# A change to a kernel

A Trainium2 kernel in raw Bass. Each change is traced through the code before it is run; then its result is given, and at the end why.

## The inputs

From the reference program:

~~~python
kernel_name = 'mk_adj_preln_d4_adj_r2_7f5823'
~~~

The reference program's inputs, by name, type and shape:

~~~text
x: float32 [4096, 128]
adj: float32 [4096, 4096]
L0_gnn_weight: float32 [128, 128]
L0_gnn_bias: float32 [128]
L1_gnn_beta: float32 [1]
L2_gnn_W: float32 [128, 128]
L2_gnn_b: float32 [128]
L3_gnn_kernels: float32 [2, 128, 64]
L3_gnn_att_kernels: float32 [2, 128]
~~~

## The kernel

This version passes the check below. Parts that the changes do not touch are left out, as marked.

~~~python
from contextlib import ExitStack
import concourse.bass as bass
from concourse import mybir
P = 128
F = 128
N = 4096
T = N // P
HEADS = 2
FH = F // HEADS
NB = 512
J = N // NB
GRID = P // HEADS
CHUNK = 4
# ... lines 14 to 20 stand in the diff
TINY = 1e-18
F32_MIN = -3.4028234663852886e38
F32_MAX = 3.4028234663852886e38
ALU = mybir.AluOpType
# ... lines 25 to 30 stand in the diff
U8 = mybir.dt.uint8
AX_X = mybir.AxisListType.X
RMAX = bass.bass_isa.ReduceOp.max
RADD = bass.bass_isa.ReduceOp.add
class Tally:
    def __init__(self, sem):
        self.sem, self.n = sem, 0
    def up(self, ins):
        ins.then_inc(self.sem, 1)
        self.n = self.n + 1
        return ins
    def wait(self, eng):
        eng.wait_ge(self.sem, self.n)
class looped:
    def __init__(self, eng, count, *tallies):
        self.eng, self.count, self.tallies = eng, count, tallies
    def __enter__(self):
        self.cm = self.eng.Fori(0, self.count)
        i = self.cm.__enter__()
        self.base = [t.n for t, _ in self.tallies]
        for (t, per), b in zip(self.tallies, self.base):
            t.n = i * per + b
        return i
    def __exit__(self, *exc):
        r = self.cm.__exit__(*exc)
        for (t, per), b in zip(self.tallies, self.base):
            t.n = b + self.count * per
        return r
def build(nc, x, adj_t, w0, b0, beta, w2t, b2, k3, att, out):
    with ExitStack() as ctx:
        def sb(name, shape, dt):
            return ctx.enter_context(nc.sbuf_tensor(name, shape, dt))
        sems = {}
        def sem(name):
            if name not in sems:
# ... lines 66 to 83 stand in the diff
        ring0 = view(41088, 8192, F32).rearrange("p (b c) -> p b c", c=NB)
        STAGES, TQ, NQ = 4, 4, 256
        stage = view(49408, 16384, F32).rearrange("p (s t n) -> p s t n", s=STAGES, n=NQ)
        key_diag = view(41088, 8192, BF16).rearrange("p (t k) -> p t k", k=P)
        slots = view(65792, 512, F32).rearrange("p (b k) -> p b k", b=2)
        keys = view(25728, 4096, F32).rearrange("p (i k) -> p i k", k=KEEP)
        tmp = [view(b, 4096, I32) for b in (0, 4096)]
        tri = view(8192, 512, F32)
        flag = view(8704, 128, F32)
        cnt = view(8832, 128, F32)
        seen = view(8960, 128, F32)
# ... lines 95 to 107 stand in the diff
        tp = view(32768, 16384, F32).rearrange("p (t f) -> p t f", f=F)
        dt_ = view(32768, 16384, F32)
        hp = view(32768, 16640, F32).rearrange("p (t c) -> p t c", c=130)
        gs2 = view(32768, 24704, BF16).rearrange("p (t c) -> p t c", c=SPLIT_W)
# ... lines 112 to 118 stand in the diff
        steps = view(23296, 256, F32).rearrange("p (i h) -> p i h", h=HEADS)
        parts = view(23552, 512, F32)
        rest = view(24064, 512, F32)
# ... lines 122 to 124 left out
        RING = 5
        work3 = [view(b, 4096, F32).rearrange("p (h n) -> p h n", h=HEADS)
                 for b in (16384, 20480, 24576, 28672, 69888)]
# ... lines 128 to 136 stand in the diff
        stats = small[:, 0:192].rearrange("p (i c) -> p i c", c=6)
        mv = small[:, 192:256].rearrange("p (i c) -> p i c", c=2)
        rstd = small[:, 256:288]
        degs = small[:, 288:320]
        degp = small[:, 320:352]
        none = small[:, 352:384]
        normp = small[:, 384:416]
        neg_eps_inv = rstd
        misc = small[:, 416:512]
        eps_col = misc[:, 0:1]
        beta_col = misc[:, 1:2]
        nbeta = misc[:, 2:3]
        rowmax = misc[:, 3:4]
        rinv = misc[:, 4:8]
        zero_col = misc[:, 8:9]
        rowmax2 = misc[:, 27:28]
        trange = misc[:, 9:17]
        tstep = misc[:, 17:19]
        tmin = misc[:, 19:21]
        rinv2 = misc[:, 21:25]
# ... lines 157 to 167 stand in the diff
        zmax = rest[:, 0:HEADS * T].rearrange("p (h i) -> p h i", h=HEADS)
        theta = b2s[:].rearrange("p (h k) -> p h k", h=HEADS)
        cp = view(32768, 16640, F32).rearrange("p (t h c) -> p t h c", h=HEADS, c=FH + 1)
        ps = ctx.enter_context(nc.psum_tensor("ps", [P, 8, NB], F32))
# ... lines 172 to 174 left out
        def spread(a, t, k=1):
# ... lines 176 to 178 left out
            return v[:, bass.ds(t, k), :].rearrange("f o p -> f (o p)")
        def spread4(a, g):
            return a.rearrange("f (p t) -> f t p", t=T)[:, bass.ds(g * 4, 4), :]
        def sums1(b, s):
# ... lines 183 to 189 stand in the diff
            eng.sem_inc(sem("waits_passed"), 1)
        def tile(a, i):
            return a[:, bass.ds(i, 1), :].rearrange("p o f -> p (o f)")
        def col(a, i):
            return a[:, bass.ds(i, 1)]
        def blk(a, j, w=NB):
            return a[:, bass.ds(j * w, w)]
# ... lines 197 to 205 stand in the diff
                for q in range(QT):
                    sp.wait_ge(sem("cast"), b * QT + q + 1)
                    sp.dma_start(stage[:, q % STAGES], adj_spread[:, q * TQ:(q + 1) * TQ, bass.ds(b * NQ, NQ)]
                                 ).then_inc(sem(f"adj_in{q % STAGES}"), 16)
            sp.wait_ge(sem("agg0_used"), 2 + T)
            with nc.allow_non_contiguous_dma(reason="one word per node, once"):
                sp.dma_start(deg_dram.rearrange("(i q) -> q i", q=P), degs).then_inc(sem("deg_out"), 16)
            sp.wait_ge(sem("deg_out"), 16)
            sp.dma_start(degp, deg_dram.rearrange("(p t) -> p t", p=P)).then_inc(sem("deg_in"), 16)
            for u in range(2):
                sp.wait_ge(sem(f"v_stored{u}"), 16 * (T // 2))
# ... lines 217 to 226 stand in the diff
            sp.wait_ge(sem("rowt"), 1)
            sp.dma_start(rows_dram.rearrange("r a h (i q) -> (a h i) r q", q=P), rowt).then_inc(sem("rows_out"), 16)
            sp.wait_ge(sem("rows_out"), 16)
            sp.wait_ge(sem("ones"), 4)
            for h in range(HEADS):
                sp.dma_start(moving[32 * h:32 * h + 3, :], rows_dram[:, 0, h, :]).then_inc(sem("rank_in"), 16)
                sp.dma_start(fixed[32 * h + 3:32 * h + 6, :], rows_dram[:, 1, h, :]).then_inc(sem("rank_in"), 16)
            sp.wait_ge(sem("x3"), 1)
            sp.dma_start(out_rows, xr).then_inc(sem("out_stored"), 16)
            sp.wait_ge(sem("out_stored"), 16)
        def moments(dve, c, src, tiles):
            c.wait(dve)
            for i in tiles:
                c.up(nc.vector.bn_stats(tile(stats, i), tile(src, i)))
        def dve_front(dve, c, tag, src, ring):
# ... lines 242 to 249 left out
            with dve.Fori(0, J // 2) as g2:
                for u in range(2):
                    dve.wait_ge(sem("yt" + tag), g2 * 2 + u + 1)
                    for k in range(4):
                        i = g2 * 8 + u * 4 + k
                        ins = nc.vector.tensor_scalar(ring[:, u, k * F:(k + 1) * F], tile(src, i),
                                                      tile(mv, i)[:, 0:1], col(rstd, i), ALU.subtract, ALU.mult)
                    ins.then_inc(sem("y" + tag), 1)
        def pe_front(pe, tag, ring):
            pe.sem_inc(sem("yt" + tag), 2)
# ... lines 260 to 266 left out
        def act_front(act, tag, dst):
            act.sem_inc(sem("ht" + tag), 2)
            act.wait_ge(sem("var" + tag), 1)
            nc.scalar.activation(rstd, mv[:, :, 1], ACT.Sqrt, bias=eps_col).then_inc(sem("std" + tag), 1)
            with act.Fori(0, J // 2) as g2:
                for u in range(2):
                    act.wait_ge(sem("yt" + tag), g2 * 2 + u + 3)
                    nc.scalar.activation(blk(dst, g2 * 2 + u), ps[:, u, :], ACT.Relu).then_inc(sem("ht" + tag), 1)
        def pe_features(pe, tag, h, w):
            pe.wait_ge(sem("ht" + tag), 2 + J)
            for g2 in range(J // 2):
                for u in range(2):
                    pe.wait_ge(sem("g_read" + tag), g2 * 2 + u + 1)
                    for k in range(4):
                        ins = nc.tensor.matmul(ps[:, 2 + u, k * F:(k + 1) * F], spread(h, g2 * 8 + u * 4 + k), w,
                                               start=True, stop=True)
                    ins.then_inc(sem("g" + tag), 1)
        def act_features(act, tag, ring, dst, scale):
            act.wait_ge(sem("y" + tag), J)
            act.sem_inc(sem("g_read" + tag), 2)
# ... lines 287 to 301 left out
        def dve_features(dve, c, tag, ring, dst):
            dve.sem_inc(sem("part3" + tag), 2)
            dve.wait_ge(sem("y" + tag), J)
            c.up(nc.vector.memset(dst[:, :, 3 * F], 1.0))
            with looped(dve, J // 2, (c, 4)) as g2:
                for u in range(2):
                    r = ring[:, u].rearrange("p (k f) -> p k f", f=F)
                    d = [dst[:, bass.ds(g2 * 8 + u * 4, 4), s * F:(s + 1) * F] for s in range(3)]
                    dve.wait_ge(sem("part1" + tag), g2 * 2 + u + 1)
                    c.up(nc.vector.tensor_tensor(r, r, d[0], ALU.subtract))
# ... lines 312 to 314 left out
                    nc.vector.tensor_tensor(d[2], r, d[1], ALU.subtract).then_inc(sem("part3" + tag), 1)
            c.wait(dve)
            dve.wait_ge(sem("part3" + tag), 2 + J)
            nc.vector.memset(zero_col, 0.0).then_inc(sem("split" + tag), 1)
        def pe_aggregate(pe, i, u, tag, src, width, credit_wait):
            pe.wait_ge(sem("agg" + tag + "_used"), credit_wait)
            for t in range(T):
                ins = nc.tensor.matmul(ps[:, u, 0:width], adj8[:, t, i * P:(i + 1) * P], src[:, t, 0:width],
# ... lines 323 to 325 left out
        def _(pool):
            nc.gpsimd.memset(ident[:], 0.0).then_inc(sem("id0"), 1)
            nc.gpsimd.iota(grid[:], [[1, GRID]], base=0, channel_multiplier=0,
                           allow_small_or_imprecise_dtypes=True).then_inc(sem("id0"), 1)
            pool.wait_ge(sem("id0"), 2)
            nc.gpsimd.affine_select(out=ident[:], in_=ident[:], compare_op=ALU.not_equal, fill=1.0, base=0,
                                    pattern=[[-1, P]], channel_multiplier=1).then_inc(sem("ident"), 1)
            nc.gpsimd.iota(key_col, [[0, 1]], base=P, channel_multiplier=1,
                           allow_small_or_imprecise_dtypes=True).then_inc(sem("key_col"), 1)
            with pool.Fori(0, T // 2) as b:
                for u in range(2):
                    pool.wait_ge(sem("v"), b * 2 + u + 1)
                    pool.dma_start(table[bass.ds((b * 2 + u) * P, P), :], vring[:, u, :]
                                   ).then_inc(sem(f"v_stored{u}"), 16)
            pool.wait_ge(sem("agg0"), T)
# ... lines 341 to 380 stand in the diff
                for t in range(T):
                    pool.wait_ge(sem("pv1"), j * T + t + 1)
                    nc.gpsimd.tensor_scalar(work[:, t % 4, :], inv_bc[:, j * NB:(j + 1) * NB], neg_eps_inv[:, t:t + 1], 1.0,
                                            ALU.mult, ALU.add).then_inc(sem("den1"), 1)
# ... lines 385 to 391 left out
            nc.gpsimd.partition_all_reduce(trange[:, 4:8], trange[:, 0:4], P, RMAX).then_inc(sem("trange_all"), 1)
        @block.scalar
        def _(act):
            act.sem_inc(sem("cast"), STAGES)
# ... lines 396 to 401 left out
            act_front(act, "0", ht0)
            act_features(act, "0", ring0, gs, None)
            casts0(QT // 2, QT)
            with act.Fori(1, QB) as b:
                for q in range(QT):
                    act.wait_ge(sem(f"adj_in{q % STAGES}"), b * (16 * (QT // STAGES)) + 16 * (q // STAGES) + 16)
                    nc.scalar.activation(adj_u8[:, q * TQ:(q + 1) * TQ, bass.ds(b * NQ, NQ)], stage[:, q % STAGES],
                                         ACT.Copy, scale=ONE8).then_inc(sem("cast"), 1)
            act.sem_inc(sem("vt"), 2)
            with act.Fori(0, J // 2) as g2:
                for u in range(2):
                    act.wait_ge(sem("vt_ps"), g2 * 2 + u + 1)
# ... lines 414 to 420 stand in the diff
                    act.wait_ge(sem("mask"), r * 2 + 2)
                    nc.scalar.activation(column[:], adj_u8[:, :, bass.ds(n, 1)].rearrange("p t o -> p (t o)"),
                                         ACT.Copy, scale=1.0 / ONE8).then_inc(sem("column"), 1)
            act_front(act, "1", ht)
            act.sem_inc(sem("hp"), 2)
            with act.Fori(0, J // 2) as g2:
                for u in range(2):
                    act.wait_ge(sem("hp_ps"), g2 * 2 + u + 1)
                    nc.scalar.activation(hp[:, bass.ds(g2 * 8 + u * 4, 4), 0:F],
# ... lines 430 to 433 left out
            act.sem_inc(sem("inv_bc"), 2)
            with act.Fori(0, J // 2) as g2:
# ... lines 436 to 441 left out
            with act.Fori(0, J) as j:
                with act.Fori(0, T // 4) as tt:
# ... lines 444 to 454 left out
            act.sem_inc(sem("cp"), 2)
            with act.Fori(0, T // 4) as g2:
                for u in range(2):
                    t0 = g2 * 4 + u * 2
                    act.wait_ge(sem("cp_ps"), g2 * 2 + u + 1)
                    src = ps[:, 2 + u, 0:2 * (F + 2)].rearrange("p (k f) -> p k f", f=F + 2)
# ... lines 461 to 494 left out
        @block.tensor
        def _(pe):
# ... lines 497 to 503 stand in the diff
                    if i % (NQ // P) == 0:
                        pe.wait_ge(sem("cast"), i // (NQ // P) * QT + STAGES + QT)
# ... lines 506 to 513 left out
            for i in range(T):
                for k in range(CHUNKS):
                    if i * CHUNKS + k >= 4:
                        pe.wait_ge(sem("ranked"), i * CHUNKS + k - 3)
# ... lines 518 to 520 left out
                                               key_diag[:, tt, :], start=True, stop=True)
                    ins.then_inc(sem("key_ps"), 1)
# ... lines 523 to 530 stand in the diff
                for u in range(2):
                    pe.wait_ge(sem("vt"), g2 * 2 + u + 1)
                    for k in range(4):
# ... lines 534 to 543 stand in the diff
                    for half in range(2):
                        pe.wait_ge(sem("mask_used"), r * 2 + half + 1)
                        for t in range(T // 2):
                            tt = half * (T // 2) + t
                            ins = nc.tensor.matmul(ps[:, 4 * half + t // 4, (t % 4) * P:(t % 4 + 1) * P],
                                                   column[:, tt:tt + 1].to_broadcast([P, P]), ident_bf[:],
                                                   start=True, stop=True)
                        ins.then_inc(sem("mask"), 1)
            pe.wait_ge(sem("pooled"), 1)
            for g2 in range(J // 2):
                for u in range(2):
                    pe.wait_ge(sem("x0"), g2 * 2 + u + 1)
                    for k in range(4):
                        ins = nc.tensor.transpose(ps[:, u, k * P:(k + 1) * P], blk(dt_, g2 * 8 + u * 4 + k, P), ident[:])
# ... lines 558 to 560 left out
            for g2 in range(J // 2):
                for u in range(2):
                    pe.wait_ge(sem("hp"), g2 * 2 + u + 1)
                    for k in range(4):
                        ins = nc.tensor.transpose(ps[:, 2 + u, k * F:(k + 1) * F], spread(ht, g2 * 8 + u * 4 + k), ident[:])
                    ins.then_inc(sem("hp_ps"), 1)
            pe.wait_ge(sem("inv"), 1)
            for g in range(J):
                pe.wait_ge(sem("inv_bc"), g + 1)
                for k in range(4):
                    ins = nc.tensor.matmul(ps[:, g % 2, k * P:(k + 1) * P],
                                           normp[:, g * 4 + k:g * 4 + k + 1].to_broadcast([P, P]), ident[:],
# ... lines 573 to 576 left out
            pe.sem_inc(sem("pv1"), 4)
# ... lines 578 to 623 left out
            for g in range(J):
# ... lines 625 to 631 left out
                ins.then_inc(sem("cnt"), 1)
# ... lines 633 to 672 left out
        def _(dve):
            c = Tally(sem("dve_chain"))
            c.up(nc.vector.memset(zero_col, 0.0))
            dve.wait_ge(sem("ident"), 1)
            c.up(nc.vector.tensor_copy(ident_bf[:], ident[:]))
# ... lines 678 to 683 left out
            for t in range(T):
                ins = nc.vector.tensor_scalar(key_diag[:, t, :], ident[:], key_col, float(2 ** t), ALU.mult, ALU.mult)
            ins.then_inc(sem("key_diag"), 1)
            dve.wait_ge(sem("w_in"), 16 * 6)
            dve.sem_inc(sem("agg0_used"), 2)
            m = Tally(sem("match_chain"))
            def add0(i, u, stored, step):
                v = vring[:, u, :]
                if step == 0:
                    dve.wait_ge(sem("agg0"), i + 1)
                    if stored is not None:
                        dve.wait_ge(sem(f"v_stored{u}"), stored)
                    c.up(nc.vector.tensor_reduce(v, ps[:, u, 0:3 * F].rearrange("p (s f) -> p f s", s=3), AX_X, ALU.add))
# ... lines 697 to 703 stand in the diff
            def keep(i, u, k):
                if k == 0:
                    wait_reg(dve, sem("ranked"), i * CHUNKS + CHUNKS)
                if k == 2 * (KEEP // 8) - 1:
# ... lines 708 to 717 left out
            def rank0(i, u, stored, first=False):
                for k in range(CHUNKS):
                    wait_reg(dve, sem("key_ps"), i * CHUNKS + k + 1)
                    nc.vector.max(slots[:, u, k * 8:(k + 1) * 8], ps[:, 4 + k % 4, :]).then_inc(sem("ranked"), 1)
# ... lines 722 to 727 left out
            with looped(dve, T // 2 - 1, (c, 4), (m, 4 * (KEEP // 8))) as b:
                rank0(b * 2 + 2, 0, b * 16 + 16)
                rank0(b * 2 + 3, 1, b * 16 + 16)
            for k in range(2 * (KEEP // 8)):
# ... lines 732 to 734 left out
            c.up(nc.vector.tensor_scalar(none, degs, 0.0, F32_MIN, ALU.is_equal, ALU.mult))
            allk = keys.rearrange("p i k -> p (i k)")
            f0 = tmp[0].bitcast(F32)
            c.wait(dve)
            c.up(nc.vector.tensor_scalar(f0, allk, 0.0, None, ALU.is_gt))
            c.wait(dve)
# ... lines 741 to 842 stand in the diff
                    dve.wait_ge(sem("pooled_ps"), g2 * 2 + u + 1)
                    four = pooled[:, bass.ds(g2 * 8 + u * 4, 4), :].rearrange("p k f -> p (k f)")
                    nc.vector.tensor_tensor(four, four, ps[:, u, :], ALU.max).then_inc(sem("x0"), 1)
                    dve.wait_ge(sem("x0"), g2 * 2 + u + 3)
                    for k in range(4):
                        i = g2 * 8 + u * 4 + k
                        ins = nc.vector.scalar_tensor_tensor(tile(xr, i), tile(pooled, i), col(none, i),
                                                             tile(xr, i), ALU.add, ALU.add)
# ... lines 851 to 856 left out
            for t in range(T):
                c.wait(dve)
                c.up(nc.vector.tensor_tensor_reduce(work[:, 3, 0:F], hp[:, t, 0:F], hp[:, t, 0:F], 1.0, 0.0,
                                                    ALU.mult, ALU.add, normp[:, t:t + 1]))
            c.wait(dve)
            nc.vector.memset(zero_col, 0.0).then_inc(sem("sumsq"), 1)
            c.up(nc.vector.tensor_scalar(nbeta, beta_col, -1.0, None, ALU.mult))
# ... lines 864 to 870 left out
            nc.vector.tensor_scalar(neg_eps_inv, normp, -COS_EPS, None, ALU.mult).then_inc(sem("neg_eps_inv"), 1)
            nc.vector.memset(zero_col, 0.0).then_inc(sem("inv"), 1)
            with dve.Fori(0, J // 2) as g2:
                for u in range(2):
                    dve.wait_ge(sem("inv_bc"), g2 * 2 + u + 3)
                    four = spread4(ht, g2 * 2 + u)
                    nc.vector.tensor_tensor(four, four, spread4(inv_bc, g2 * 2 + u), ALU.mult).then_inc(sem("unit"), 1)
            dve.sem_inc(sem("cos1"), 4)
            dve.sem_inc(sem("x1b"), 2)
            def four_tiles(j, tt):
                def cosines(u):
# ... lines 882 to 885 left out
                    nc.vector.tensor_tensor(w, w, ps[:, u, :], ALU.mult).then_inc(sem("cos1"), 1)
                def masked(u):
                    w = work[:, u, :]
                    dve.wait_ge(sem("exp1"), j * T + tt * 4 + u + 1)
                    nc.vector.tensor_tensor(w, w, adj_u8[:, bass.ds(tt * 4 + u, 1), bass.ds(j * NB, NB)].rearrange(
                        "p o n -> p (o n)"), ALU.mult).then_inc(sem("prob1"), 1)
# ... lines 892 to 930 left out
            nc.vector.memset(zero_col, 0.0).then_inc(sem("deg1"), 1)
# ... lines 932 to 936 left out
            nc.vector.memset(zero_col, 0.0).then_inc(sem("deg_inv"), 1)
# ... lines 938 to 949 left out
            nc.vector.memset(zero_col, 0.0).then_inc(sem("att"), 1)
            dve.sem_inc(sem("agg2_used"), 2)
# ... lines 952 to 974 left out
            nc.vector.tensor_scalar(trange[:, 2:4], trange[:, 2:4], -1.0, None, ALU.mult).then_inc(sem("trange"), 1)
# ... lines 976 to 992 left out
            nc.vector.memset(zero_col, 0.0).then_inc(sem("ind"), 1)
            for g in range(J):
                dve.wait_ge(sem("cnt"), g + 1)
# ... lines 996 to 998 left out
                nc.vector.tensor_reduce(steps[:, 4 * g:4 * g + 4, :], reach.rearrange("p (i h k) -> p i h k", i=4, h=HEADS),
                                        AX_X, ALU.add).then_inc(sem("reach"), 1)
# ... lines 1001 to 1027 left out
            def masked3(g):
# ... lines 1029 to 1031 left out
                nc.vector.scalar_tensor_tensor(w, w, F32_MAX, adj8[:, t:t + 1, j * NB:(j + 1) * NB].to_broadcast(
                    [P, HEADS, NB]), ALU.min, ALU.mult).then_inc(sem("prob3"), 1)
# ... lines 1034 to 1056 left out
            nc.vector.memset(zero_col, 0.0).then_inc(sem("x3"), 1)
# ... lines 1058 to 1081 left out
~~~

## The check

Each version is built for the chip and then run in the instruction-level simulator with its race detector on. The run must end, and the outputs must be finite and agree with the reference within bounds. A version can fail by a data race, a semaphore race, a deadlock, NaN or inf, wrong values, a read of memory that it has not written, or a refusal by the build. The simulator fills memory that was never written with NaN and refuses most reads of bytes that still belong to an earlier tile.

## Change 1, to the kernel above

~~~diff
--- before.py
+++ after.py
@@ -14,7 +14,12 @@
 CHUNKS = T // CHUNK
 KEEP = 32
 KEY0 = 134 * P
-GATHERS = 4
+HEAD = 8
+GROUPS = ((0, HEAD, T), (T - HEAD, 0, HEAD))
+CLASSES = KEEP // 2 + 2
+ROW = KEEP // 2 + 1
+SLOTS = 8
+BODY = 16
 ROOM = 60.0
 LN_EPS = 1e-5
 COS_EPS = 1e-7
@@ -25,6 +30,7 @@
 ACT = mybir.ActivationFunctionType
 F32 = mybir.dt.float32
 BF16 = mybir.dt.bfloat16
+I16 = mybir.dt.int16
 FP8 = mybir.dt.float8e4
 I32 = mybir.dt.int32
 U32 = mybir.dt.uint32
@@ -66,18 +72,20 @@
                 sems[name] = ctx.enter_context(nc.semaphore(name))
             return sems[name]
         rows_dram = nc.dram_tensor("score_rows", (3, 2, HEADS, N), BF16).ap()
-        list_dram = nc.dram_tensor("dense_rows", (2 * N, 1), I32).ap()
+        list_dram = nc.dram_tensor("sorted_lists", (N, ROW), I32).ap()
+        pool_dram = nc.dram_tensor("pooled_rows", (N, F), F32).ap()
         table = nc.dram_tensor("v_table", (N + 1, F), F32).ap()
         deg_dram = nc.dram_tensor("deg_rows", (N,), F32).ap()
         adj8 = sb("adj8", [P, T, N], FP8)
         ONE8 = 56.0
         adj_u8 = adj8[:].bitcast(U8)
-        arena = sb("arena", [P, 73984 // 4], F32)
+        arena = sb("arena", [P, 74000 // 4], F32)
         def view(at, nbytes, dt):
             v = arena[:, at // 4:(at + nbytes) // 4]
             return v if dt == F32 else v.bitcast(dt)
         SPLIT_W = 3 * F + 2
         CP_W = HEADS * (FH + 1)
+        HB = 4 * NB
         x0 = view(0, 16384, F32).rearrange("p (i f) -> p i f", f=F)
         ht0 = view(24704, 16384, F32)
         gs = view(0, 24704, BF16).rearrange("p (t c) -> p t c", c=SPLIT_W)
@@ -95,13 +103,26 @@
         pos = view(9088, 128, I32)
         posf = view(9216, 128, F32)
         ids = view(9344, 128, I32)
-        scan = view(9472, 512, F32).rearrange("p (b w i) -> p b w i", b=2, w=2)
-        tile_max = view(9984, 256, F32).rearrange("p (w i) -> p w i", w=2)
+        turns = view(9472, 128, I32)
+        order = view(9600, 128, F32)
+        ends = view(9728, 128, F32)
+        top = view(9856, 128, F32)
+        word_id = view(9984, 128, F32)
+        last = view(10112, 4, F32)
+        rows_out = view(10240, T * ROW * 4, I32).rearrange("p (i w) -> p i w", w=ROW)
+        turn_of = view(12416, 2048, F32)
+        passed = view(14464, 1024, BF16)
+        CELLS = CLASSES * T
+        spot = [CLASSES * g0 for g0, _, _ in GROUPS] + [CELLS]
+        member = view(16384, CELLS * 4, F32)
+        place = view(18688, CELLS * 4, F32)
         LIST_END = 16
         rows_list = view(0, 16384, I32)[0:1, :]
         pooled = view(16384, 16384, F32).rearrange("p (i f) -> p i f", f=F)
-        index = view(65792, 4096, I32).rearrange("p (i k) -> p i k", k=KEEP)
-        gathered = view(69888, 2048, F32).rearrange("p (s f) -> p s f", f=F)
+        index = view(65792, 4096, I32)
+        flat = view(65792, 4112, I32)
+        gathered = view(69904, SLOTS * 512, F32).rearrange("p (s f) -> p s f", f=F)
+        sorted_rows = view(69904, T * ROW * 4, I32).rearrange("p (i w) -> p i w", w=ROW)
         vring = view(24704, 1024, F32).rearrange("p (b f) -> p b f", b=2)
         xr = view(0, 16384, F32).rearrange("p (i f) -> p i f", f=F)
         ht = view(16384, 16384, F32)
@@ -112,7 +133,8 @@
         vt = view(49408, 16384, F32)
         inv_bc = view(49408, 16384, F32)
         work = view(65792, 8192, F32).rearrange("p (b c) -> p b c", c=NB)
-        junk = view(71936, 2048, U8)
+        w0s = view(66432, 512, F32)
+        b0s = view(66944, 512, F32)
         ind = view(16384, 4096, FP8).rearrange("p (t k) -> p t k", k=P)
         reach = view(20480, 2048, F32)
         rowt = view(22528, 768, BF16).rearrange("p (r q) -> p r q", r=3)
@@ -128,9 +150,7 @@
         flip = view(65792, 4096, F32).rearrange("p (h n) -> p h n", h=HEADS)
         ident = sb("ident", [P, P], F32)
         ident_bf = sb("ident_bf", [P, P], BF16)
-        w0s = sb("w0s", [P, F], F32)
         w2s = sb("w2s", [P, F], F32)
-        b0s = sb("b0s", [P, F], F32)
         b2s = sb("b2s", [P, F], F32)
         k3s = sb("k3s", [P, F + 2], F32)
         small = sb("small", [P, 512], F32)
@@ -157,11 +177,16 @@
         s_col = misc[:, 25:27]
         tneigh = sb("tneigh", [P, T * HEADS], F32)[:].rearrange("p (t h) -> p t h", h=HEADS)
         control = sb("control", [P, 4, T], I32)
-        index_now = sb("index_now", [P, GATHERS], I32)[:]
+        row_ids = control[:, 2, :]
+        turn_tile = sb("turn_tile", [P, N // SLOTS], I32)[0:1, :]
+        index_now = sb("index_now", [P, BODY], I32)[:]
+        rows_flip = small[0:T, 0:P].bitcast(I32)
+        ones_col = misc[:, 30:31]
         best = view(66304, 128, F32)
         key_col = misc[:, 28:29]
         minus_one = misc[:, 29:30]
         column = view(49152, 64, BF16)
+        ones_bf = view(49216, 64, BF16)[:, 0:1]
         grid = sb("grid", [P, GRID], F32)
         part_self = parts[:, 0:HEADS * T].rearrange("p (h i) -> p h i", h=HEADS)
         part_neigh = parts[:, HEADS * T:2 * HEADS * T].rearrange("p (h t) -> p h t", h=HEADS)
@@ -183,7 +208,6 @@
             return ps[:, 4 + 2 * b + s // 2, s % 2 * (NB // 2):(s % 2 + 1) * (NB // 2)]
         QB = N // NQ
         QT = T // TQ
-        HB = 4 * NB
         block = ctx.enter_context(nc.Block())
         def wait_reg(eng, s, value):
             eng.wait_ge(s, value)
@@ -197,9 +221,9 @@
         @block.sync
         def _(sp):
             sp.dma_start(x0, x_rows).then_inc(sem("x0_in"), 16)
-            for dst, src in ((w0s[:], w0), (w2s[:], w2t),
+            for dst, src in ((w0s, w0), (w2s[:], w2t),
                              (k3s[:, 0:F].rearrange("p (h f) -> p h f", h=HEADS), k3.rearrange("h d f -> d h f")),
-                             (b0s[:], b0.partition_broadcast(P)), (b2s[:], b2.partition_broadcast(P)),
+                             (b0s, b0.partition_broadcast(P)), (b2s[:], b2.partition_broadcast(P)),
                              (beta_col, beta.partition_broadcast(P))):
                 sp.dma_start(dst, src).then_inc(sem("w_in"), 16)
             with sp.Fori(0, QB) as b:
@@ -217,10 +241,19 @@
             sp.wait_ge(sem("key_ps"), CHUNKS * T)
             sp.dma_start(tp, table[0:N].rearrange("(p t) f -> p t f", p=P)).then_inc(sem("tp_in"), 16)
             sp.wait_ge(sem("row_put"), 16 * T)
-            sp.dma_start(rows_list, list_dram[0:N].rearrange("n o -> o n")).then_inc(sem("rows_in"), 16)
+            sp.dma_start(sorted_rows.rearrange("p i w -> p (i w)"),
+                         list_dram.rearrange("(q i) w -> q (i w)", q=P)).then_inc(sem("sorted_in"), 16)
+            sp.wait_ge(sem("rows_flip"), 1)
+            sp.wait_ge(sem("control"), 1)
+            far = sp.value_load(control[0:1, 1, 2:3], min_val=0, max_val=N - HEAD * P)
+            sp.dma_start(rows_list[:, 0:N - HEAD * P], rows_flip[0:T - HEAD, :]).then_inc(sem("far_in"), 16)
+            sp.wait_ge(sem("far_in"), 16)
+            sp.dma_start(rows_list[:, bass.ds(far, HEAD * P)], rows_flip[T - HEAD:T, :]).then_inc(sem("rows_in"), 16)
             sp.dma_start(xr[LIST_END:P], x_rows[LIST_END:P]).then_inc(sem("xr_in"), 16)
             sp.wait_ge(sem("pooled"), 1)
             sp.dma_start(xr[0:LIST_END], x_rows[0:LIST_END]).then_inc(sem("xr_in"), 16)
+            sp.wait_ge(sem("pool_put"), 16 * T)
+            sp.dma_start(pooled, pool_dram.rearrange("(i q) f -> q i f", q=P)).then_inc(sem("pooled_in"), 16)
             sp.wait_ge(sem("x1b"), 2 + J)
             sp.dma_start(work[:, 2, 0:HEADS * F], att.rearrange("h f -> (h f)").partition_broadcast(P)
                          ).then_inc(sem("att_in"), 16)
@@ -341,40 +374,40 @@
             nc.gpsimd.memset(tri, 0.0).then_inc(sem("tri0"), 1)
             pool.wait_ge(sem("tri0"), 1)
             pool.dma_start(table[N:N + 1, :], tri[0:1, :]).then_inc(sem("zero_row"), 16)
-            pool.dma_start(list_dram[0:N].rearrange("(p t) o -> p (t o)", p=P), tri[:, 0:T].bitcast(I32)
-                           ).then_inc(sem("zero_row"), 16)
-            pool.wait_ge(sem("zero_row"), 32)
-            nc.gpsimd.affine_select(out=tri, in_=tri, compare_op=ALU.is_ge, fill=1.0, base=0,
-                                    pattern=[[-1, P]], channel_multiplier=1).then_inc(sem("tri"), 1)
+            pool.wait_ge(sem("zero_row"), 16)
+            nc.gpsimd.affine_select(out=tri, in_=tri, compare_op=ALU.is_gt, fill=-1.0, base=0,
+                                    pattern=[[1, P]], channel_multiplier=-1).then_inc(sem("tri"), 1)
             nc.gpsimd.iota(ids, [[P, T]], base=0, channel_multiplier=1).then_inc(sem("ids"), 1)
-            pool.wait_ge(sem("flag"), 1)
-            nc.gpsimd.partition_all_reduce(tile_max[:, 0, :], seen, P, RMAX).then_inc(sem("tile_max"), 1)
-            nc.gpsimd.partition_all_reduce(tile_max[:, 1, :], flag, P, RADD).then_inc(sem("tile_max"), 1)
-            pool.wait_ge(sem("ids"), 1)
+            nc.gpsimd.iota(turn_of, [[1, N // SLOTS]], base=0, channel_multiplier=0,
+                           allow_small_or_imprecise_dtypes=True).then_inc(sem("turn_of"), 1)
+            pool.wait_ge(sem("rows_out"), 1)
             pool.wait_ge(sem("pos"), 1)
             for i in range(T):
                 pool.indirect_dma_start(list_dram, bass.IndirectOffsetOnAxis(pos[:, i:i + 1].bitcast(U32), 0),
-                                        ids[:, i:i + 1], None).then_inc(sem("row_put"), 16)
+                                        rows_out[:, i, :], None).then_inc(sem("row_put"), 16)
+            pool.wait_ge(sem("turns"), 1)
+            nc.gpsimd.partition_all_reduce(top, seen, P, RMAX).then_inc(sem("top"), 1)
             for u in range(2):
                 pool.wait_ge(sem(f"v_stored{u}"), 16 * (T // 2))
-            pool.wait_ge(sem("index"), 1)
+            pool.wait_ge(sem("flat"), 1)
             pool.wait_ge(sem("control"), 1)
-            with pool.Fori(0, T) as i:
-                turns = pool.value_load(control[0:1, 0, bass.ds(i, 1)], min_val=1, max_val=KEEP // GATHERS)
-                before = pool.value_load(control[0:1, 1, bass.ds(i, 1)], min_val=0, max_val=T * KEEP // GATHERS)
-                with pool.Fori(0, turns) as k:
-                    turn = before + k
-                    for half in range(2):
-                        h = GATHERS // 2
-                        pool.wait_ge(sem("used"), turn * GATHERS + half * h + h)
-                        nc.gpsimd.tensor_copy(index_now[:, half * h:(half + 1) * h],
-                                              index[:, bass.ds(i, 1), bass.ds(k * GATHERS + half * h, h)].rearrange(
-                                                  "p o k -> p (o k)")).then_inc(sem("index_now"), 1)
-                        wait_reg(pool, sem("index_now"), turn * 2 + half + 1)
-                        for s in range(half * h, (half + 1) * h):
-                            pool.indirect_dma_start(gathered[:, s, :], None, table,
-                                                    bass.IndirectOffsetOnAxis(index_now[:, s:s + 1].bitcast(U32), 0)
-                                                    ).then_inc(sem(f"gathered{s}"), 16)
+            rounds = pool.value_load(control[0:1, 1, 0:1], min_val=1, max_val=T * KEEP // BODY)
+            nc.gpsimd.tensor_copy(index_now[:, 0:4], flat[:, 0:4]).then_inc(sem("index_now"), 1)
+            with pool.Fori(0, rounds) as r:
+                for k in range(BODY // 4):
+                    nxt = (k + 1) % 4
+                    nc.gpsimd.tensor_copy(index_now[:, nxt * 4:nxt * 4 + 4], flat[:, bass.ds(r * BODY + (k + 1) * 4, 4)]
+                                          ).then_inc(sem("index_now"), 1)
+                    wait_reg(pool, sem("index_now"), r * 4 + k + 1)
+                    for s in range(k * 4, k * 4 + 4):
+                        wait_reg(pool, sem("used"), r * BODY + s + 1)
+                        pool.indirect_dma_start(gathered[:, s % SLOTS, :], None, table,
+                                                bass.IndirectOffsetOnAxis(index_now[:, s:s + 1].bitcast(U32), 0)
+                                                ).then_inc(sem(f"gathered{s % SLOTS}"), 16)
+            wait_reg(pool, sem("used"), rounds * BODY + SLOTS)
+            for i in range(T):
+                pool.indirect_dma_start(pool_dram, bass.IndirectOffsetOnAxis(row_ids[:, i:i + 1].bitcast(U32), 0),
+                                        pooled[:, i, :], None).then_inc(sem("pool_put"), 16)
             pool.wait_ge(sem("inv_bc"), 2 + J)
             pool.wait_ge(sem("neg_eps_inv"), 1)
             for j in range(J):
@@ -414,7 +447,7 @@
                     nc.scalar.activation(blk(vt, g2 * 2 + u), ps[:, u, :], ACT.Copy).then_inc(sem("vt"), 1)
             act.wait_ge(sem("rows_in"), 16)
             act.wait_ge(sem("control"), 1)
-            count = act.value_load(control[0:1, 2, T - 1:T], min_val=0, max_val=N)
+            count = act.value_load(control[0:1, 1, 1:2], min_val=0, max_val=N)
             with act.If(count > 0):
                 with act.Fori(0, count) as r:
                     n = act.value_load(rows_list[:, bass.ds(r, 1)], min_val=0, max_val=N - 1)
@@ -497,7 +530,7 @@
             pe.wait_ge(sem("ident"), 1)
             pe_front(pe, "0", ring0)
             pe.wait_ge(sem("w_in"), 16 * 6)
-            pe_features(pe, "0", ht0, w0s[:])
+            pe_features(pe, "0", ht0, w0s)
             pe.wait_ge(sem("split0"), 1)
             def aggregate0(i, t0, t1):
                 if t0 == 0:
@@ -523,8 +556,14 @@
                     if i + 1 < T:
                         aggregate0(i + 1, k * CHUNK, (k + 1) * CHUNK)
             pe.wait_ge(sem("tri"), 1)
-            pe.wait_ge(sem("flag"), 1)
-            nc.tensor.matmul(ps[:, 2, 0:T], tri, flag, start=True, stop=True).then_inc(sem("rank"), 1)
+            pe.wait_ge(sem("member"), 1)
+            pe.wait_ge(sem("ranked"), CHUNKS * T)
+            for g in range(2):
+                cells = member[:, spot[g]:spot[g + 1]]
+                nc.tensor.matmul(ps[:, 4 + g, 0:spot[g + 1] - spot[g]], ones_col.to_broadcast([P, P]), cells,
+                                 start=True, stop=True).then_inc(sem("totals"), 1)
+                nc.tensor.matmul(ps[:, 2 + g, 0:spot[g + 1] - spot[g]], tri, cells, start=True, stop=True
+                                 ).then_inc(sem("above"), 1)
             pe.wait_ge(sem("tp_in"), 16)
             pe.wait_ge(sem("agg0_used"), 2 + T)
             for g2 in range(J // 2):
@@ -534,10 +573,13 @@
                         ins = nc.tensor.transpose(ps[:, u, k * P:(k + 1) * P], tile(tp, g2 * 8 + u * 4 + k), ident[:])
                     ins.then_inc(sem("vt_ps"), 1)
             pe.wait_ge(sem("vt"), 2 + J)
+            pe.wait_ge(sem("word_id"), 1)
+            nc.tensor.transpose(ps[0:T, 2, 0:P], word_id, ident[:]).then_inc(sem("flip_ids"), 1)
+            pe.wait_ge(sem("passed"), 1)
+            nc.tensor.matmul(ps[:, 3, :], ones_bf[0:T, :].to_broadcast([T, P]), passed[0:T, :], start=True, stop=True).then_inc(sem("tiles_passed"), 1)
             pe.sem_inc(sem("mask"), 2)
             pe.wait_ge(sem("control"), 1)
-            pe.wait_ge(sem("ranked"), CHUNKS * T)
-            count = pe.value_load(control[0:1, 2, T - 1:T], min_val=0, max_val=N)
+            count = pe.value_load(control[0:1, 1, 1:2], min_val=0, max_val=N)
             with pe.If(count > 0):
                 with pe.Fori(0, count) as r:
                     pe.wait_ge(sem("column"), r + 1)
@@ -697,7 +739,7 @@
                     nc.vector.tensor_copy(col(degs, i), ps[:, u, 3 * F:3 * F + 1]).then_inc(sem("agg0_used"), 1)
                 elif step == 1:
                     c.wait(dve)
-                    c.up(nc.vector.tensor_tensor(v, v, b0s[:], ALU.add))
+                    c.up(nc.vector.tensor_tensor(v, v, b0s, ALU.add))
                 else:
                     c.wait(dve)
                     nc.vector.tensor_scalar(v, v, 0.0, None, ALU.max).then_inc(sem("v"), 1)
@@ -741,102 +783,153 @@
             c.up(nc.vector.tensor_reduce(cnt, f0.rearrange("p (i k) -> p i k", k=KEEP), AX_X, ALU.add))
             c.wait(dve)
             c.up(nc.vector.tensor_tensor(flag, cnt, degs, ALU.is_lt))
+            c.up(nc.vector.memset(ones_col, 1.0))
             c.wait(dve)
             c.up(nc.vector.tensor_tensor(seen, cnt, flag, ALU.mult))
             c.wait(dve)
-            nc.vector.tensor_tensor(seen, cnt, seen, ALU.subtract).then_inc(sem("flag"), 1)
-            flat = index.rearrange("p i k -> p (i k)")
-            c.up(nc.vector.tensor_scalar(flat, allk.bitcast(I32), 16, 7, ALU.logical_shift_right,
+            c.up(nc.vector.tensor_tensor(turns, cnt, seen, ALU.subtract))
+            c.wait(dve)
+            c.up(nc.vector.tensor_scalar(turns, turns, 1.0, None, ALU.add))
+            c.wait(dve)
+            c.up(nc.vector.tensor_scalar(turns, turns, 1, None, ALU.logical_shift_right))
+            c.wait(dve)
+            c.up(nc.vector.scalar_tensor_tensor(order, flag, -float(CLASSES - 1), turns, ALU.mult, ALU.subtract))
+            c.wait(dve)
+            c.up(nc.vector.tensor_scalar(order, order, float(CLASSES - 1), None, ALU.add))
+            c.wait(dve)
+            for g, (g0, i0, i1) in enumerate(GROUPS):
+                cells = member[:, spot[g]:spot[g + 1]].rearrange("p (k i) -> p k i", k=CLASSES)
+                ins = nc.vector.tensor_tensor(
+                    cells, order[:, i0:i1].unsqueeze(1).to_broadcast([P, CLASSES, i1 - i0]),
+                    grid[:, 0:CLASSES].unsqueeze(2).to_broadcast([P, CLASSES, i1 - i0]), ALU.is_equal)
+                if g == 0:
+                    c.up(ins)
+            ins.then_inc(sem("member"), 1)
+            c.up(nc.vector.tensor_scalar(index, allk.bitcast(I32), 16, 7, ALU.logical_shift_right,
                                          ALU.logical_shift_right))
             c.up(nc.vector.tensor_scalar(tmp[0], allk.bitcast(I32), 16, P - 1, ALU.logical_shift_right, ALU.bitwise_and))
             c.wait(dve)
+            for g, (g0, i0, i1) in enumerate(GROUPS):
+                dve.wait_ge(sem("totals"), g + 1)
+                c.up(nc.vector.tensor_tensor_scan(place[:, spot[g]:spot[g + 1]],
+                                                  zero_col.to_broadcast([P, spot[g + 1] - spot[g]]),
+                                                  ps[:, 4 + g, 0:spot[g + 1] - spot[g]], float(g0 * P), ALU.add, ALU.add))
+            c.wait(dve)
+            c.up(nc.vector.tensor_scalar(last, place[:, spot[1] + HEAD - 1:spot[1] + HEAD], -float(N - HEAD * P), None,
+                                         ALU.add))
+            c.up(nc.vector.tensor_copy(control[:, 1, 2:3], place[:, T - HEAD - 1:T - HEAD]))
+            c.wait(dve)
+            c.up(nc.vector.tensor_tensor(control[:, 1, 1:2], last, place[:, T - HEAD - 1:T - HEAD], ALU.add))
+            for g, (g0, i0, i1) in enumerate(GROUPS):
+                dve.wait_ge(sem("above"), g + 1)
+                where = place[:, spot[g]:spot[g + 1]]
+                c.wait(dve)
+                c.up(nc.vector.tensor_tensor(where, where, ps[:, 2 + g, 0:spot[g + 1] - spot[g]], ALU.add))
+            c.wait(dve)
+            c.up(nc.vector.tensor_tensor(place, place, member, ALU.mult))
+            c.wait(dve)
+            for g, (g0, i0, i1) in enumerate(GROUPS):
+                c.up(nc.vector.tensor_reduce(posf[:, i0:i1], place[:, spot[g]:spot[g + 1]].rearrange(
+                    "p (k i) -> p i k", k=CLASSES), AX_X, ALU.add))
+            c.wait(dve)
+            c.up(nc.vector.tensor_copy(pos, posf))
+            c.wait(dve)
+            c.up(nc.vector.tensor_scalar(ends.bitcast(I32), pos, P - 1, None, ALU.bitwise_and))
+            c.up(nc.vector.tensor_scalar(top.bitcast(I32), pos, 7, None, ALU.logical_shift_right))
+            c.wait(dve)
+            nc.vector.scalar_tensor_tensor(pos, ends.bitcast(I32), float(T), top.bitcast(I32), ALU.mult, ALU.add
+                                           ).then_inc(sem("pos"), 1)
             c.up(nc.vector.tensor_scalar(tmp[0], tmp[0], float(T), -float(KEY0 // P), ALU.mult, ALU.add))
             c.wait(dve)
-            c.up(nc.vector.tensor_tensor(flat, flat, tmp[0], ALU.add))
-            c.wait(dve)
-            c.up(nc.vector.tensor_scalar(tmp[1], flat, 0.0, float(N + KEY0 // P), ALU.is_lt, ALU.mult))
-            c.wait(dve)
-            nc.vector.tensor_tensor(flat, flat, tmp[1], ALU.add).then_inc(sem("index"), 1)
-            dve.wait_ge(sem("tile_max"), 2)
-            c.up(nc.vector.tensor_scalar(control[:, 0, :], tile_max[:, 0, :], float(GATHERS - 1), None, ALU.add))
-            c.wait(dve)
-            c.up(nc.vector.tensor_scalar(control[:, 0, :], control[:, 0, :], GATHERS.bit_length() - 1, None,
+            c.up(nc.vector.tensor_tensor(index, index, tmp[0], ALU.add))
+            c.wait(dve)
+            c.up(nc.vector.tensor_scalar(tmp[1], index, 0.0, float(N + KEY0 // P), ALU.is_lt, ALU.mult))
+            dve.wait_ge(sem("ids"), 1)
+            c.up(nc.vector.scalar_tensor_tensor(rows_out[:, :, KEEP // 2], turns, float(N), ids, ALU.mult, ALU.add))
+            c.wait(dve)
+            nc.vector.tensor_tensor(rows_out.bitcast(I16)[:, :, 0:KEEP], index.rearrange("p (i k) -> p i k", k=KEEP),
+                                    tmp[1].rearrange("p (i k) -> p i k", k=KEEP), ALU.add).then_inc(sem("rows_out"), 1)
+            c.up(nc.vector.memset(ones_bf, 1.0))
+            dve.wait_ge(sem("rows_out"), 1)
+            c.up(nc.vector.memset(flat, N))
+            dve.wait_ge(sem("sorted_in"), 16)
+            words = sorted_rows[:, :, KEEP // 2]
+            c.up(nc.vector.tensor_scalar(turns, words, N.bit_length() - 1, None, ALU.logical_shift_right))
+            c.up(nc.vector.tensor_scalar(row_ids, words, N - 1, None, ALU.bitwise_and))
+            c.wait(dve)
+            c.up(nc.vector.tensor_copy(word_id, row_ids))
+            nc.vector.tensor_copy(seen, turns).then_inc(sem("turns"), 1)
+            c.wait(dve)
+            nc.vector.memset(zero_col, 0.0).then_inc(sem("word_id"), 1)
+            dve.wait_ge(sem("top"), 1)
+            c.up(nc.vector.tensor_scalar(top, top, 1.0, None, ALU.max))
+            c.wait(dve)
+            c.up(nc.vector.tensor_tensor_scan(ends, zero_col.to_broadcast([P, T]), top, 0.0, ALU.add, ALU.add))
+            c.wait(dve)
+            c.up(nc.vector.tensor_tensor(posf, ends, top, ALU.subtract))
+            c.up(nc.vector.tensor_tensor(order[0:T, :], ends[0:T, :], ident[0:T, 0:T], ALU.mult))
+            c.up(nc.vector.tensor_scalar(turns[:, 0:1], ends[:, T - 1:T], float(BODY // 2 - 1), None, ALU.add))
+            c.wait(dve)
+            c.up(nc.vector.tensor_scalar(control[:, 0, :], posf, 2.0, None, ALU.mult))
+            c.up(nc.vector.tensor_reduce(last[0:T, :], order[0:T, :], AX_X, ALU.add))
+            c.up(nc.vector.tensor_scalar(control[:, 1, 0:1], turns[:, 0:1], (BODY // 2).bit_length() - 1, None,
                                          ALU.logical_shift_right))
-            c.wait(dve)
-            c.up(nc.vector.tensor_scalar(control[:, 0, :], control[:, 0, :], 1.0, None, ALU.max))
-            c.wait(dve)
-            c.up(nc.vector.tensor_copy(scan[:, 0, 0, :], control[:, 0, :]))
-            c.up(nc.vector.tensor_copy(scan[:, 0, 1, :], tile_max[:, 1, :]))
-            a, step = 0, 1
-            while step < T:
+            dve.wait_ge(sem("turn_of"), 1)
+            c.wait(dve)
+            nc.vector.tensor_scalar(passed[0:T, :], turn_of[0:T, :], last[0:T, :], None, ALU.is_ge).then_inc(sem("passed"), 1)
+            for i in range(T):
+                at = dve.value_load(control[0:1, 0, i:i + 1], min_val=0, max_val=(T - 1) * KEEP)
                 c.wait(dve)
-                c.up(nc.vector.tensor_copy(scan[:, 1 - a, :, 0:step], scan[:, a, :, 0:step]))
-                c.up(nc.vector.tensor_tensor(scan[:, 1 - a, :, step:T], scan[:, a, :, step:T], scan[:, a, :, 0:T - step],
-                                             ALU.add))
-                a, step = 1 - a, 2 * step
-            c.wait(dve)
-            c.up(nc.vector.tensor_copy(control[:, 3, :], scan[:, a, 0, :]))
-            c.up(nc.vector.tensor_tensor(control[:, 1, :], scan[:, a, 0, :], control[:, 0, :], ALU.subtract))
-            c.wait(dve)
-            nc.vector.tensor_copy(control[:, 2, :], scan[:, a, 1, :]).then_inc(sem("control"), 1)
-            c.up(nc.vector.tensor_tensor(posf, scan[:, a, 1, :], tile_max[:, 1, :], ALU.subtract))
-            dve.wait_ge(sem("rank"), 1)
-            c.wait(dve)
-            c.up(nc.vector.tensor_tensor(posf, posf, ps[:, 2, 0:T], ALU.add))
-            dve.wait_ge(sem("ids"), 1)
-            c.up(nc.vector.tensor_scalar(cnt, ids, float(N), None, ALU.add))
-            c.wait(dve)
-            c.up(nc.vector.tensor_tensor(posf, posf, cnt, ALU.subtract))
-            c.wait(dve)
-            c.up(nc.vector.tensor_tensor(posf, posf, flag, ALU.mult))
-            c.wait(dve)
-            nc.vector.tensor_tensor(pos, posf, cnt, ALU.add).then_inc(sem("pos"), 1)
+                c.up(nc.vector.tensor_copy(flat[:, bass.ds(at, KEEP)], sorted_rows.bitcast(I16)[:, i, 0:KEEP]))
+            c.wait(dve)
+            nc.vector.memset(zero_col, 0.0).then_inc(sem("flat"), 1)
+            dve.wait_ge(sem("flip_ids"), 1)
+            nc.vector.tensor_copy(rows_flip, ps[0:T, 2, 0:P]).then_inc(sem("rows_flip"), 1)
+            dve.wait_ge(sem("tiles_passed"), 1)
+            c.up(nc.vector.tensor_scalar(turn_tile, ps[0:1, 3, :], float(T - 1), None, ALU.min))
+            c.wait(dve)
+            nc.vector.memset(zero_col, 0.0).then_inc(sem("control"), 1)
             c.up(nc.vector.memset(pooled, 0.0))
             dve.wait_ge(sem("vt"), 2 + J)
             c.up(nc.vector.memset(dt_, 0.0))
             c.wait(dve)
             dve.sem_inc(sem("mask_used"), 2)
-            dve.sem_inc(sem("used"), GATHERS)
+            dve.sem_inc(sem("used"), SLOTS)
             dve.wait_ge(sem("rows_in"), 16)
-            dense = dve.value_load(control[0:1, 2, T - 1:T], min_val=0, max_val=N)
-            every = dve.value_load(control[0:1, 3, T - 1:T], min_val=1, max_val=T * KEEP // GATHERS)
+            dense = dve.value_load(control[0:1, 1, 1:2], min_val=0, max_val=N)
+            rounds = dve.value_load(control[0:1, 1, 0:1], min_val=1, max_val=T * KEEP // BODY)
             def dense_half(r, half):
                 if half:
                     dve.wait_ge(sem("mask_used"), r * 2 + 3)
                 wait_reg(dve, sem("mask"), r * 2 + half + 3)
-                nc.vector.tensor_tensor_reduce(junk, vt[:, half * HB:(half + 1) * HB],
-                                               ps[:, 4 * half:4 * half + 4, :].rearrange("p b n -> p (b n)"), 1.0,
+                shown = ps[:, 4 * half:4 * half + 4, :].rearrange("p b n -> p (b n)")
+                nc.vector.tensor_tensor_reduce(shown, vt[:, half * HB:(half + 1) * HB], shown, 1.0,
                                                rowmax if half else 0.0, ALU.mult, ALU.max,
                                                rowmax2 if half else rowmax).then_inc(sem("mask_used"), 1)
                 if half:
                     n = dve.value_load(rows_list[:, bass.ds(r, 1)], min_val=0, max_val=N - 1)
                     dve.wait_ge(sem("mask_used"), r * 2 + 4)
                     nc.vector.tensor_copy(col(dt_, n), rowmax2).then_inc(sem("row_max"), 1)
-            with dve.Fori(0, T) as i:
-                turns = dve.value_load(control[0:1, 0, bass.ds(i, 1)], min_val=1, max_val=KEEP // GATHERS)
-                before = dve.value_load(control[0:1, 1, bass.ds(i, 1)], min_val=0, max_val=T * KEEP // GATHERS)
-                with dve.Fori(0, turns) as k:
-                    turn = before + k
-                    r = turn >> 1
-                    for s in range(GATHERS):
-                        dve.wait_ge(sem(f"gathered{s}"), turn * 16 + 16)
-                        dve.wait_ge(sem("used"), turn * GATHERS + GATHERS + s)
-                        nc.vector.tensor_tensor(tile(pooled, i), tile(pooled, i), gathered[:, s, :], ALU.max
-                                                ).then_inc(sem("used"), 1)
-                        if s == GATHERS // 2 - 1:
-                            with dve.If(turn < dense * 2):
-                                with dve.If((turn & 1) < 1):
-                                    dense_half(r, 0)
-                                with dve.If((turn & 1) > 0):
-                                    dense_half(r, 1)
-            with dve.If(dense * 2 > every):
-                with dve.If((every & 1) > 0):
-                    dense_half(every >> 1, 1)
-                with dve.Fori((every + 1) >> 1, dense) as r:
-                    dense_half(r, 0)
-                    dense_half(r, 1)
+            with dve.Fori(0, rounds) as r:
+                for s in range(BODY):
+                    if s % 2 == 0:
+                        i = dve.value_load(turn_tile[:, bass.ds(r * (BODY // 2) + s // 2, 1)], min_val=0, max_val=T - 1)
+                    dve.wait_ge(sem(f"gathered{s % SLOTS}"), r * (BODY // SLOTS * 16) + s // SLOTS * 16 + 16)
+                    dve.wait_ge(sem("used"), r * BODY + SLOTS + s)
+                    nc.vector.tensor_tensor(tile(pooled, i), tile(pooled, i), gathered[:, s % SLOTS, :], ALU.max
+                                            ).then_inc(sem("used"), 1)
+                    if s % 4 == 3:
+                        n = r * (BODY // 4) + s // 4
+                        with dve.If(n < dense):
+                            dense_half(n, 0)
+                            dense_half(n, 1)
+            with dve.If(dense > rounds * (BODY // 4)):
+                with dve.Fori(rounds * (BODY // 4), dense) as n:
+                    dense_half(n, 0)
+                    dense_half(n, 1)
             nc.vector.memset(zero_col, 0.0).then_inc(sem("pooled"), 1)
             dve.wait_ge(sem("xr_in"), 32)
+            dve.wait_ge(sem("pooled_in"), 16)
             dve.sem_inc(sem("x0"), 2)
             with dve.Fori(0, J // 2) as g2:
                 for u in range(2):
~~~

### Trace

1. Diff inventory.
   - Constants: `HEAD`, `GROUPS`, `CLASSES` 18, `ROW` 17, `SLOTS` 8, `BODY` 16, `I16`.
   - DRAM: `list_dram` (N, 17) and new `pool_dram`.
   - Arena grows to 74000 bytes with new views; `w0s`/`b0s` move into it; `junk` goes. New `turn_tile`, `index_now` (16 columns), `rows_flip`, `ones_bf`, `ones_col`.
   - SP: sorted lists in, two `rows_list` DMAs, `pooled` reload.
   - Pool: `tri` sign, `turn_of`, 17-word scatter, `top`, gather loop, `pool_put`.
   - ACT: the count moves to `control[0:1, 1, 1:2]`.
   - PE: totals and above in banks 4, 5, 2, 3; id flip in bank 2; tiles-passed matmul in bank 3.
   - DVE: sort, lists, control, pooling loop, `dense_half` writing PSUM.

2. Space. Printed tensors per partition: adj8 131072, arena 74000, ident 512, ident_bf 256, w2s 512, b2s 512, k3s 520, small 2048, tneigh 256, control 512, turn_tile 2048, index_now 64, grid 256. The sum is 212568. The Trainium skill gives about 208 KiB usable, about 212,800. Rounding arena and k3s up to 32 bytes adds 40. It fits by about 200 bytes, provided the omitted lines allocate nothing; they cannot be checked.

3. Do the moved weights collide? `w0s` is 66432..66944 and `b0s` 66944..67456; `slots` ends at 66304, `best` at 66432, and `stage` at 65792. `index` (65792..69888) covers them, but is written only after the last `add0` on DVE, and `w0s` was read by `pe_features` before any aggregation. No collision.

4. Is the sort a permutation? `tri` keeps 0 where j>p and fills -1 elsewhere, so the matmul gives minus the members at partitions >= j. The scan gives inclusive ends, so end minus that is start plus members before. Group 0 has 18*24=432 columns, base 0; group 1 has 144, base 3072. Flagged rows have turns (0+1)>>1=0, order 17-17-0=0; unflagged rows have 17-turns, 1..17. Class 0 is exactly the dense rows. Every position is hit once, so all of `list_dram` is written without the removed zero fill.

5. Address `(pos & 127)*32 + (pos >> 7)` matches the read `"(q i) w -> q (i w)"`. The id word is `turns*4096+ids`, undone by shift 12 and mask 4095. Indices reach 4096, inside int16; an empty key gives -134+4230=4096, the zero row. `rows_out` is incremented after `c.wait`, so word 16 is done too.

6. PSUM. Banks 4 and 5 receive totals after `ranked` reaches CHUNKS*T. Banks 2 and 3 are read by DVE before `word_id` and `passed`, which gate their next PE writes. While DVE reads bank 2 for `rows_flip`, PE may write only bank 3. Mask matmuls wait for `control`. No two engines meet in one bank.

7. `zero_col` is set under `word_id` and then read by the `ends` scan: is it ordered? Between them stand `tensor_scalar(top, ...)` with `c.up` and a `c.wait`. The Trainium skill calls the DVE queue strict FIFO and says a semaphore or one intervening DVE op removes the stale read. Both are present.

8. Cyclic wait? Pool scatters after `pos`; SP loads `sorted_in`; DVE raises `turns`; Pool reduces `top`; DVE raises `passed`. PE reaches the flip after `vt` and `word_id`; `vt` needs ACT and `tp_in`, and SP issues `tp` before waiting on `row_put`. DVE then takes `flip_ids` and `tiles_passed` and raises `control`. SP's `rows_flip` wait precedes its `control` wait. The chain is acyclic.

9. Flat list. Tile offset is twice the preceding turns, at most 31*32=992, and 992+32=1024. Each copy overwrites the previous tile's tail, with `c.wait` before each. Pool's furthest read is 63*16+16..+20 = 1024..1028, the four extra words set by `memset(flat, N)`. Padding after the end holds tile 31's own keys or N, and `turn_tile` is capped at 31, so nothing foreign is maximised in.

10. Turn table. `last[p]` is `ends[p]` on partition p; `passed` marks turn >= end; the ones matmul counts tiles passed. Turn t covers entries 2t and 2t+1, matching `r * (BODY // 2) + s // 2`, at most 511. Rounds are (total+7)>>3, from 4 to 64.

11. Gather credits. For gather g Pool waits `used` >= g+1; used starts at 8, so op g-8, the slot's last reader, is done. First trip g=0 needs 1; r=1, s=3 needs 20, op 11. DVE waits `gathered` r*32+(s//8)*16+16: r=1, s=9 gives 64, the slot's fourth DMA. One DMA per slot semaphore is in flight.

12. `index_now` reuse. At group n the copy overwrites group n-3's columns, gathers 4n-12..4n-9. Pool last waited `used` >= 4n, so op 4n-9 is done and those gathers landed. The margin is exact and sufficient. The current group waits for n+1 copies while copy n+1 is queued; the Pool queue is strict FIFO, and each core stays in its own partitions.

13. Dense half. `tensor_tensor_reduce(shown, vt, shown)` has one PSUM input and an fp32 PSUM output over exactly the same addresses. PE refills a half only at `mask_used` r*2+half+1: r=1, half 0 waits 3, reached after DVE's r=0 half 0. DVE waits 3+2r before half 1 and 4+2r before copying `rowmax2`. The remainder loop starts at rounds*4, the count served inside.

14. `rows_list`. First 3072 words come from `rows_flip[0:24]`; after `far_in`, 1024 words land at `far` <= 3072, inside 4096. It covers `passed` and `rows_out` on partition 0, but `control` follows the tiles-passed matmul and `row_put` is complete. Shapes are [1,3072] against [24,128], equal in count; whether the builder accepts that is not printed. This stays an open risk.

15. Pooled return. Pool waits `used` rounds*16+8, scatters by `row_ids`, a permutation; SP waits 16*T and reloads `(i q)`, matching ids i*128+p. DVE waits `pooled_in`. The `pooled` memset over `vring` follows `vt`, hence `tp_in` and SP's `v_stored` waits.

16. Registers: DVE now makes 32 unrolled `value_load` calls for `at`, plus eight for `i`. Whether they are released is not shown, so a refusal is possible but unsupported.

17. Weighing: no certain fault was met. Residual risks are build refusals in steps 14 and 16, then the tight space sum. The riskiest new access is the refill of `index_now` under running gathers, closed by `wait_reg(pool, sem("used"), r * BODY + s + 1)`. The forecast is a pass.

Verdict before the run: it passes the check (chance of passing: 70 in 100).

### Result

The version failed with a data race.

~~~text
RaceCondition: Single-core race (core 0)
WRITE(arena) without proper synchronization with prior op READ(arena) which is Pool instruction #477, but this WRITE is only synchronized with Pool instructions through #472.
Prior Instruction I-466 :  PL TensorCopy out=[dt.int32@index_now_set:[[16, 128], [1, 4]]] in=[dt.int32@arena_set:R[Pool_tmp_471][[18500, 128], [1, 4]]]  update:S[index_now]++1
Current Instruction I-12946 : DVE TensorScalarPtr out=[dt.float32@arena_set+16704:[[18500, 128], [1, 128]]] in=[dt.float32@arena_set:R[DVE_tmp_12953][[18500, 128], [1, 128]], dt.float32@small_set:R[DVE_tmp_12961][[512, 128], [1, 1]], dt.float32@small_set:R[DVE_tmp_12967][[512, 128], [1, 1]]] op0=AluOpType.subtract reverse0=False op1=AluOpType.mult reverse1=False apply_transpose=False is_tensor_scalar_addr=False is_scalar_tensor_tensor=False is_tensor_tensor_scan=False negate_second_output=False 
~~~

## Trying a fix

The current instruction is a DVE write at arena+16704; the prior one is the Pool `tensor_copy` of four `flat` words, #477. `flat` starts at 65792/4 = 16448, so the write covers words 256 to 383. It is likely `dve_front` for layer 1, k=2, whose call is left out. Each trip copies the next group before gathering the current one. The last trip makes copy 4*rounds+1, reading from word 16*rounds, but its wait stops at `r * 4 + k + 1` = 4*rounds. No later wait counts that prefetch, so the final gathers order DVE only behind copy #472. The changed copy of group k+1 set this off. Pool must wait for 4*rounds+1 before the `pool_put` scatters, whose completion already reaches DVE through SP and `pooled_in`. The other new Pool compute outputs have waits.

~~~diff
--- before.py
+++ after.py
@@ -406,4 +406,5 @@
                                                 ).then_inc(sem(f"gathered{s % SLOTS}"), 16)
             wait_reg(pool, sem("used"), rounds * BODY + SLOTS)
+            wait_reg(pool, sem("index_now"), rounds * 4 + 1)
             for i in range(T):
                 pool.indirect_dma_start(pool_dram, bass.IndirectOffsetOnAxis(row_ids[:, i:i + 1].bitcast(U32), 0),
~~~

One copy before the loop and four in each trip give exactly 4*rounds+1 increments, so the wait ends and no later increment exists. The scatters then follow the last read of `flat`, and `pool_put`, `pooled_in` and DVE's wait carry that order to the ring write. No memory or semaphore is added. What remains is a second fault in later code that this race hid; the build and the whole pooling loop have already run. Chance of passing: 85 in 100.

The patched version failed with a semaphore race.

~~~text
SemaphoreRace: SP (I-170) waits for semaphore $127 rows_out >= 16, which can be met part-way through SP (I-168) (incremented it to 17): on hardware the wait may pass before all of it has landed.
~~~

### A second try, on top of the first

The first race is no longer reported; the run now stops at a fault it hid. SP waits for `rows_out` >= 16 although I-168 brings it to 17. Change 1 gives DVE's write of the `rows_out` view `.then_inc(sem("rows_out"), 1)`, while SP already uses that name for its `rows_dram` store. `sem(name)` returns one semaphore for both. DVE adds 1, then the DMA adds 16, so SP's wait passes with one DMA increment outstanding, and the `moving` and `fixed` loads can read unlanded bytes. The new use needs its own name at its increment and at both of its waits. Waiting for 17 would also count right, but the Trainium skill's DMA page asks for a dedicated semaphore at 0 before first DMA use. No other printed new name is reused.

~~~diff
--- before.py
+++ after.py
@@ -381,5 +381,5 @@
             nc.gpsimd.iota(turn_of, [[1, N // SLOTS]], base=0, channel_multiplier=0,
                            allow_small_or_imprecise_dtypes=True).then_inc(sem("turn_of"), 1)
-            pool.wait_ge(sem("rows_out"), 1)
+            pool.wait_ge(sem("lists_ready"), 1)
             pool.wait_ge(sem("pos"), 1)
             for i in range(T):
@@ -850,7 +850,7 @@
             c.wait(dve)
             nc.vector.tensor_tensor(rows_out.bitcast(I16)[:, :, 0:KEEP], index.rearrange("p (i k) -> p i k", k=KEEP),
-                                    tmp[1].rearrange("p (i k) -> p i k", k=KEEP), ALU.add).then_inc(sem("rows_out"), 1)
+                                    tmp[1].rearrange("p (i k) -> p i k", k=KEEP), ALU.add).then_inc(sem("lists_ready"), 1)
             c.up(nc.vector.memset(ones_bf, 1.0))
-            dve.wait_ge(sem("rows_out"), 1)
+            dve.wait_ge(sem("lists_ready"), 1)
             c.up(nc.vector.memset(flat, N))
             dve.wait_ge(sem("sorted_in"), 16)
~~~

`rows_out` again starts at 0 and receives only the DMA's 16, so SP's wait needs the whole store. `lists_ready` receives one DVE increment, which the Pool scatter and the DVE `memset` of `flat` each await. One semaphore is added; a full set would refuse the build, which seems unlikely. A later wait or value fault may still be hidden, but the remaining printed code is mostly unchanged. Chance of passing: 87 in 100.

The patched version passed the check.

The last run passed, so both waits now count what they must. It was not run on a chip, and the second patch was not run without the first. Nothing of the change is given up: the prefetch and the eight gather slots stay, and Pool waits for one copy after the loop. The first try placed the DVE write in `dve_front` by a call that is left out; the passing run does not settle that.

## Why change 1 failed

The rule, borne out by the runs, is that a write to reused bytes needs a synchronised completion of each earlier compute read; DMAs that the same engine issues after that read prove issue, not completion, unless that engine has waited for the read's completion or drained before it issues them. Before the change each half turn waited for its own copy, `turn * 2 + half + 1`, so none was left over. On a chip this pair alone only upsets the checker: the last copy fills `index_now[:, 0:4]`, the four gathers issued after it read only columns 12 to 15, and no printed line reads columns 0 to 3 again.

The second rule is that a wait on a DMA's semaphore must need its full 16 on top of every other increment that is ordered neither after the wait nor after those 16. Before the change no printed line but SP's used `rows_out`, from 0. That fault could harm a chip.

The trace in hindsight. Step 9 counted how far Pool reads and step 12 checked the reuse of `index_now`, but neither asked who awaits the last copy or when `flat`'s bytes are reused. Step 17 then called the refill closed by `used`, which holds for the columns that the copy writes but not for its read of `flat`. Counting the copies against the last awaited value, and noting `work = view(65792, 8192, F32)`, would have shown the gap.

Step 5 accepted `.then_inc(sem("rows_out"), 1)` without looking for another user of that semaphore, though `sp.wait_ge(sem("rows_out"), 16)` was printed. The first run stopped before that wait.

To carry over. When a loop is changed to prefetch one item ahead, count the increments against the last awaited value and find who awaits the extra read before its source bytes are reused. For each newly used semaphore name, search the whole kernel for an existing user.
